# A change to a kernel

A Trainium2 kernel in raw Bass. Each change is traced through the code before it is run; then its result is given, and at the end why.

## The inputs

The reference program's inputs, by name, type and shape:

~~~text
x: float32 [2, 1024, 640]
ctx_768: float32 [2, 2048, 384]
L0_xattn_Wq: float32 [640, 640]
L0_xattn_Wk: float32 [384, 640]
L0_xattn_Wv: float32 [384, 640]
L0_xattn_Wq_ca: float32 [4, 640]
L0_xattn_Wk_ca: float32 [384, 640]
L0_xattn_Wv_ca: float32 [384, 640]
L0_xattn_Wout: float32 [640, 640]
L0_xattn_b_out: float32 [640]
~~~

## The kernel

This version passes the check below. Parts that the changes do not touch are left out, as marked.

~~~python
from contextlib import ExitStack
from dataclasses import dataclass
from typing import Callable
import concourse.bass as bass
from concourse import mybir
import numpy as np
F32 = mybir.dt.float32
F32R = mybir.dt.float32r
ALU = mybir.AluOpType
ACT = mybir.ActivationFunctionType
AX = mybir.AxisListType.X
P = 128
B, SQ, HID = 2, 1024, 640
SKV, CD, NT = 2048, 384, 4
SK = SKV - NT
NH = 8
D = HID // NH
# ... lines 18 to 24 stand in the diff
LASTK = SK - (KT - 1) * P
ST = SQ // P
G = B * NH
DA = D + 1
LO_A = P - D
LO_B = D - LO_A
SHIFT = D + LO_B
RING = 5
MAX_FROM = 6
PB = 4
PF = 3
NA = 3
MXN = ST * SKV // CH
STEPS = MXN + 1
PHASE = 512
FIRST_PIECES = (2, 3, 2, 3, 3, 2, 3, 3, 2, 3, 3, 3)
# ... lines 41 to 47 stand in the diff
    return np.linspace(0, CD - 1, SQ).astype(np.int64)
def token_row(h):
    return 32 * (h % 4) + 16 * (h // 4)
def quarter(h):
    return slice(32 * (h % 4), 32 * (h % 4 + 1))
def products(a, b):
    return ((a[0], b[0]), (a[0], b[1]), (a[1], b[0]))
@dataclass
class Stage:
    sync: Callable
    gpsimd: Callable
    scalar: Callable
    vector: Callable
    tensor: Callable
# ... lines 62 to 64 left out
    def sb(self, name, shape, dt=F32):
        return self.stack.enter_context(self.nc.sbuf_tensor(name, shape, dt))
# ... lines 67 to 78 left out
    def sem(self, name):
        return self.sems.enter_context(self.nc.semaphore(name))
class Heads:
    def __init__(self, s, spare, spare2, b1, eye, mrow):
        sb, sem = s.sb, s.sem
        self.a = [sb(f"a{r}", [P, SKV + SQ], F32R) for r in range(2)]
        self.b = [sb("b0", [P, SKV + SQ], F32R), b1]
# ... lines 86 to 98 left out
        self.o_raw = [spare2[0:DA, 0:SQ], spare[0:DA, 0:SQ]]
        self.den = [None, sb("den1", [P, ST])]
        self.rden = [None, sb("rden1", [P, ST])]
        self.rbc = spare[0:D, SQ:2 * SQ]
# ... lines 103 to 107 left out
        self.s_full, self.e_done, self.ph_done = sem("at_s_full"), sem("at_exp"), sem("at_ph")
# ... lines 109 to 112 left out
    def second(self, s):
        s.align("small_pad")
        self.a.append(s.sb("a2", [P, SKV + SQ], F32R))
# ... lines 116 to 119 left out
    def queries_a(self, g):
        return self.a[g % NA][:, SKV:SKV + SQ]
    def keys_b(self, g):
        return self.b[g % 2][:, 0:SKV]
    def queries_b(self, g):
        return self.b[g % 2][:, SKV:SKV + SQ]
# ... lines 126 to 159 left out
    def score_piece(self, pe, mx_ps, g, k):
        n = g * STEPS + k
        to = mx_ps[n % 2]
# ... lines 163 to 166 left out
        if k < MXN:
            qt, c = divmod(k, SKV // CH)
            w = min(CH, SK - c * CH)
            pe.matmul(to[:, 0:w], self.queries_a(g)[:, qt * P:(qt + 1) * P], self.keys_a(g)[:, c * CH:c * CH + w],
                      start=True, stop=True).then_inc(self.mx_full, 1)
        else:
# ... lines 173 to 175 left out
            pe.matmul(to[0:ST, 0:P], self.mneg[:, g % 2, :], self.eye[:], start=True, stop=True
                      ).then_inc(self.mx_full, 1)
    def max_piece(self, dve, mx_ps, g, k):
        n = g * STEPS + k
        at = mx_ps[n % 2]
        dve.wait_ge(self.mx_full, n + 1)
        if k < MXN:
            qt, c = divmod(k, SKV // CH)
# ... lines 184 to 198 left out
    def spread(self, eng, scratch, g):
# ... lines 200 to 209 left out
        eng.dma_start(self.rbc[:, None, :], scratch["rden"][None, g:g + 1, :].to_broadcast([D, 1, SQ])
# ... lines 211 to 221 left out
def project(nc, outer, kept, w, d, scratch):
    NS = SKV // CH
    NQ = SQ // CH
    with ExitStack() as stack:
        s = Scope(nc, stack, outer.sems)
# ... lines 227 to 242 left out
        ring_out = [outer.sem(f"pj_ring_out{i}") for i in range(RING)]
        v_out = [outer.sem(f"pj_v_out{i}") for i in range(2)]
# ... lines 245 to 255 left out
        n_k = KC * HID
# ... lines 257 to 321 left out
        def sync(sp):
# ... lines 323 to 329 left out
            for b in range(B):
                nr = ns = 0
                for n, (kind, c, m) in enumerate(jobs):
# ... lines 333 to 343 left out
                    if kind in "kq":
                        hi, lo = ring[nr % RING]
                        to = scratch["kh"], scratch["kl"]
                        if kind == "q":
                            to = scratch["qh"], scratch["ql"]
                        at = (bass.ds(b * HID + m * P, P), slice(c * CH, (c + 1) * CH))
                        sp.wait_ge(hi_done, b * NSP + ns + 1)
                        sp.dma_start(to[0][at], hi[:].bitcast(F32)).then_inc(ring_out[nr % RING], 16)
                        sp.wait_ge(done, b * NJ + n + 1 + 8)
                        sp.dma_start(to[1][at], lo[:].bitcast(F32)).then_inc(ring_out[nr % RING], 16)
# ... lines 354 to 356 left out
                    if kind == "v" and m[0] == CH // P - 1:
# ... lines 358 to 362 left out
                        for i, to in enumerate((scratch["vh"], scratch["vl"])):
                            sp.dma_start(to[some, :, at:at + CH // P * DA].rearrange("h p n -> p h n"),
                                         v_t[:, i, u].rearrange("p h t d -> p h (t d)")
                                         ).then_inc(v_out[u], 16)
        def scalar(act):
# ... lines 368 to 371 left out
            def split_ctx(b, c):
                act.wait_ge(ctx_in[c % 2], (b * (NS // 2) + c // 2 + c % 2) * 16)
                act.wait_ge(full, b * NJ + read_ctx(c - 2))
                act.activation(ctx_s[c % 2][0][:], ctx_f[c % 2][:, 0], ACT.Copy).then_inc(ctx_hi, 1)
            def split_x(b, q):
# ... lines 377 to 381 left out
                act.activation(x_s[0][:], x_f[:, 0], ACT.Copy).then_inc(x_hi, 1)
# ... lines 383 to 389 left out
            for k in range(KC):
                act.wait_ge(ctx0_in[k], 16)
                act.activation(ctx_s[0][0][:, k, :], ctx_f[0][:, 0, k, :], ACT.Copy).then_inc(ctx0_hi, 1)
                act.wait_ge(wk_in[k], 16)
                act.activation(w["wk"][0][:, k, :], stages[0][1][:, k, :], ACT.Copy).then_inc(wk_hi, 1)
            def split_w(n):
                name, stage = stages[n]
                act.wait_ge(w_in[n], 16)
                act.activation(w[name][0][:], stage, ACT.Copy).then_inc(w_hi, 1)
# ... lines 399 to 401 left out
            for b in range(B):
                nr = 0
                for n, (kind, c, m) in enumerate(jobs):
# ... lines 405 to 423 left out
                    if kind == "v":
# ... lines 425 to 430 left out
                        act.activation(v_pair[0][:, u, :, t, 0:D],
                                       banks[n % 8][:, 0:HALF].rearrange("p (h d) -> p h d", d=D), ACT.Copy
                                       ).then_inc(hi_done, 1)
                    elif kind == "u":
                        if b == 0 and c == 0:
                            act.wait_ge(marks_in, 16)
                        dst = u_all[:, bass.ds(b * SQ + c * CH, CH)]
                        act.activation(dst, banks[n % 8][:], ACT.Identity, bias=marks[:, 2:3], scale=marks[:, 0:1]
                                       ).then_inc(hi_done, 1)
                    else:
                        act.wait_ge(ring_out[nr % RING], (b * (NR // RING) + nr // RING + 1) * 32)
                        act.activation(ring[nr % RING][0][:], banks[n % 8][:], ACT.Copy).then_inc(hi_done, 1)
                        nr += 1
        def vector(dve):
            def split_ctx(b, c):
                dve.wait_ge(ctx_hi, b * NS + c)
                hi, lo = ctx_s[c % 2]
                dve.tensor_tensor(lo[:], ctx_f[c % 2][:, 0], hi[:].bitcast(F32), ALU.subtract).then_inc(ctx_lo, 1)
            def split_x(b, q):
                dve.wait_ge(x_hi, b * NQ + q + 1)
                hi, lo = x_s
                dve.tensor_tensor(lo[:], x_f[:, 0], hi[:].bitcast(F32), ALU.subtract).then_inc(x_lo, 1)
# ... lines 453 to 462 left out
            for k in range(KC):
                hi, lo = ctx_s[0]
                dve.wait_ge(ctx0_hi, k + 1)
                dve.tensor_tensor(lo[:, k, :], ctx_f[0][:, 0, k, :], hi[:, k, :].bitcast(F32),
                                  ALU.subtract).then_inc(ctx0_lo, 1)
                hi, lo = w["wk"]
                dve.wait_ge(wk_hi, k + 1)
                dve.tensor_tensor(lo[:, k, :], stages[0][1][:, k, :], hi[:, k, :].bitcast(F32),
                                  ALU.subtract).then_inc(wk_lo, 1)
            def split_w(n):
                name, stage = stages[n]
                dve.wait_ge(w_hi, n)
                dve.tensor_tensor(w[name][1][:], stage, w[name][0][:].bitcast(F32),
                                  ALU.subtract).then_inc(w_lo, 1)
# ... lines 477 to 479 left out
            for b in range(B):
                nr = ns = 0
                for n, (kind, c, m) in enumerate(jobs):
# ... lines 483 to 505 left out
                    if kind == "v":
                        t, u = m
                        at = (slice(None), u, slice(None), t, slice(0, D))
                        dve.tensor_tensor(v_pair[1][at], bank[:, 0:HALF].rearrange("p (h d) -> p h d", d=D),
                                          v_pair[0][at].bitcast(F32), ALU.subtract).then_inc(done, 1)
                    elif kind == "u":
                        if b == 0 and c == 0:
                            dve.wait_ge(marks_in, 16)
                        dst = u_all[:, bass.ds(b * SQ + c * CH, CH)]
                        dve.scalar_tensor_tensor(out=dst, in0=bank[:], scalar=marks[:, 1:2], in1=dst.bitcast(F32),
                                                 op0=ALU.mult, op1=ALU.add).then_inc(done, 1)
                    else:
                        hi, lo = ring[nr % RING]
                        dve.tensor_tensor(lo[:], bank[:], hi[:].bitcast(F32), ALU.subtract).then_inc(done, 1)
                        nr += 1
                    ns += 1
        def tensor(pe):
            def first_keys():
                for k in range(KC):
                    for i, (a, y) in enumerate(products(w["wk"], ctx_s[0])):
# ... lines 526 to 532 left out
                        for m in range(MC):
                            mm = pe.matmul(banks[m][:], a[:, k, m * P:(m + 1) * P], y[:, k, :],
                                           start=k == 0 and i == 0, stop=k == KC - 1 and i == 2)
                            if k == KC - 1 and i == 2:
                                mm.then_inc(full, 1)
            pe.sem_inc(done, 8)
            pe.sem_inc(full, NJ)
            for b in range(B):
                for n, (kind, c, m) in enumerate(jobs):
# ... lines 542 to 553 left out
                    if kind == "m":
# ... lines 555 to 559 left out
                        pe.matmul(bank[:], ca[quarter(h), at:at + (P - 1) * KC + 1:KC],
                                  u_all[quarter(h), bass.ds(b * SQ + u * CH, CH)], start=True, stop=True
# ... lines 562 to 564 left out
                    mm = None
                    for k in range(nk):
                        if kind == "k":
                            pairs = [(a[:, k, m * P:(m + 1) * P], y[:, k, :])
                                     for a, y in products(w["wk"], ctx_s[c % 2])]
                            to = bank[:]
                        elif kind == "v":
                            t, u = m
                            pairs = [(a[:, k, t * P:(t + 1) * P], y[:, k, u * HALF:(u + 1) * HALF])
                                     for a, y in products(ctx_s[c % 2], w["wv"])]
                            to = bank[:, 0:HALF]
                        elif kind == "q":
                            pairs = [(a[:, k, m * P:(m + 1) * P], y[:, k, :]) for a, y in products(w["wq"], x_s)]
                            to = bank[:]
                        else:
                            pairs = [(a[:, k, :], y[:, k, :]) for a, y in products(w["wqca"], x_s)]
                            to = bank[:]
                        for i, (a, y) in enumerate(pairs):
                            mm = pe.matmul(to, a, y, start=k == 0 and i == 0, stop=k == nk - 1 and i == 2)
                    mm.then_inc(full, 1)
        def written(eng):
# ... lines 586 to 590 left out
        def evicted(pe, left):
            pe.wait_ge(done, B * NJ + 8 - left)
        return Stage(sync, gpsimd, scalar, vector, tensor), written, evicted
def spread_tokens(act, kept, to, b, h):
    at = (b * 2 + h // 4) * CD
    return act.activation(to[:, h * CD:(h + 1) * CD], kept["ca"][:, at:at + CD].bitcast(F32), ACT.Copy,
                          scale=kept["marks"][:, 5 + h % 4:6 + h % 4])
def shift_tokens(eng, kept, ca, b):
    for h in range(NH):
        r = token_row(h) + 3 * NT
# ... lines 601 to 603 left out
def tokens(nc, outer, kept, at, written, evicted, d, scratch):
    with ExitStack() as stack:
        s = Scope(nc, stack, outer.sems)
        wqT = kept["wqT"]
        wout = wqT
        wkca, wvca, caT, mask = kept["wkca"], kept["wvca"], kept["caT"], kept["mask"]
        s.align("heads_pad")
        ca = [s.sb("ca0", [P, NH * CD], F32R), kept["ca1"]]
        xn = [s.sb("xn0", [P, ST, NH, DA]), kept["xn1"]]
        s.align("xn0_pad")
        onehot_f = kept["ca_f"][:, 0:SQ]
# ... lines 615 to 622 stand in the diff
        s2 = s.sb("s2", [P, B, KC, HT])
        t2 = s.sb("t2", [P, B, KC * NH])
        r2 = s.sb("r2", [P, B, KC * NH])
        f_ps = [s.psum(f"f_ps{i}", [P, CH]) for i in range(2)]
        s_ps = [s.psum(f"s_ps{i}", [P, 2, CH]) for i in range(2)]
        acc_t = [s.psum(f"acc_t_ps{i}", [P, CH]) for i in range(2)]
        acc_ps = [a[0:DA, 0:CD] for a in acc_t]
        t_ps = [a[:, CD:CD + KC * (HT + 2)].rearrange("p (c n) -> p c n", c=KC) for a in acc_t]
        wqT_in, wout_in = kept["wqT_in"], s.sem("tk_wout_in")
        tok_full, tok_done, bd_done = s.sem("tk_tok_full"), s.sem("tk_tok"), s.sem("tk_bd")
        wk2_in, wk2_full, wk2_done = s.sem("tk_wk2_in"), s.sem("tk_wk2_full"), s.sem("tk_wk2")
        vw_full, vw_hi, vw_done = s.sem("tk_vw_full"), s.sem("tk_vw_hi"), s.sem("tk_vw")
        ca0_done = s.sem("tk_ca0")
        pairs = ST // 2
        xn_in = [[s.sem(f"tk_xn_in{j}") for j in range(pairs)], kept["xn1_in"]]
        oh_in, oh_done, eye_in = s.sem("tk_onehot_in"), s.sem("tk_onehot"), s.sem("tk_eye_in")
        ntop_in = kept["ntop_in"]
# ... lines 640 to 645 stand in the diff
        spans = []
        for c in range(KC):
            q = np.flatnonzero(idx // P == c)
            lo, hi = int(q[0]), int(q[-1]) + 1
            cuts = [lo, CH, hi] if lo < CH < hi else [lo, hi]
            spans += [(c, a, z) for a, z in zip(cuts, cuts[1:])]
        order = (1, 0)
        heads = [(b, h) for b in order for h in range(NH)]
        rows = lambda a: a.rearrange("(m p) n -> p m n", p=P)
        def maxima(k):
            k -= MAX_FROM * pairs
# ... lines 657 to 659 left out
        def sync(sp):
            xv = d["x_ones"].rearrange("b (t p) (h d) -> b p t h d", p=P, d=DA)
            def values(b):
                for t in range(ST):
                    sp.dma_start(xn[b][:, t], xv[b, :, t]).then_inc(xn_in[b][t // 2], 16)
            written(sp)
# ... lines 666 to 668 left out
            sp.dma_start(wout[:], rows(d["wout"])).then_inc(wout_in, 16)
            at.load_a(sp, scratch, 0)
            values(0)
            sp.wait_ge(kept["ca_lo"], 1)
            sp.dma_start(onehot_f, d["onehot"]).then_inc(oh_in, 16)
            sp.wait_ge(at.kb_ones, 1)
            at.load_b(sp, scratch, 0)
            at.load_v(sp, scratch, 0)
            at.load_a(sp, scratch, 1)
            sp.wait_ge(ca0_done, NH)
            shift_tokens(sp, kept, ca[0], 0)
# ... lines 680 to 685 stand in the diff
            pool.wait_ge(at.one_done, 1)
            pool.wait_ge(eye_in, 16)
            pool.tensor_tensor(at.eye[:], eye_f[:], at.one[:].to_broadcast([P, P]), ALU.mult).then_inc(at.eye_done, 1)
            pool.wait_ge(oh_in, 16)
            pool.tensor_tensor(onehot[:], onehot_f, at.one[:].to_broadcast([P, SQ]), ALU.mult).then_inc(oh_done, 1)
        def scalar(act):
            def raw_out(n):
                act.wait_ge(pv_done, (n + 1) * pairs)
                if n >= 2:
                    act.wait_ge(t_full, n - 1)
                act.activation(raw[n % 2][:], acc_ps[n % 2], ACT.Copy).then_inc(raw_done, 1)
            def exp2(i):
# ... lines 698 to 713 stand in the diff
                    act.wait_ge(s_full, k + 1)
                    if k >= 3:
                        act.wait_ge(pv_done, k - 2)
                    act.activation(p1[k % 3][:], s_ps[k % 2][:, :, 0:CD], ACT.Exp,
                                   scale=SCALE).then_inc(e_done, 1)
                    if j == 1 and n:
                        raw_out(n - 1)
                    if n in (2, 3):
                        spread_tokens(act, kept, ca[0], 0, (n - 2) * pairs + j).then_inc(ca0_done, 1)
                if n == NH:
# ... lines 724 to 735 stand in the diff
                steps[0] += 1
                ins.then_inc(step, 1)
                dve.wait_ge(step, steps[0])
            def fold(n):
                b, h = heads[n]
                dve.wait_ge(t_full, n + 1)
                chained(dve.reciprocal(rden[:, n % 2, :], t_ps[n % 2][:, :, HT]))
                for c in range(KC):
                    r = rden[:, n % 2, c:c + 1]
                    if h == 0:
                        chained(dve.tensor_scalar(s2[:, b, c, :], t_ps[n % 2][:, c, 0:HT], r, None, ALU.mult))
                    else:
                        chained(dve.scalar_tensor_tensor(out=s2[:, b, c, :], in0=t_ps[n % 2][:, c, 0:HT], scalar=r,
                                                         in1=s2[:, b, c, :], op0=ALU.mult, op1=ALU.add))
            def center(b):
                v = s2[:, b].rearrange("p c (h t) -> p (c h) t", t=NT)
                chained(dve.tensor_reduce(t2[:, b, :], v, AX, ALU.max))
                dve.tensor_tensor(v, v, t2[:, b, :, None].to_broadcast([P, KC * NH, NT]),
                                  ALU.subtract).then_inc(d2_done, 1)
            def weigh(i, b):
                v = s2[:, b].rearrange("p c (h t) -> p (c h) t", t=NT)
                dve.wait_ge(e2_done, i + 1)
                chained(dve.tensor_reduce(t2[:, b, :], v, AX, ALU.add))
                chained(dve.reciprocal(r2[:, b, :], t2[:, b, :]))
                by = r2[:, b, :].rearrange("p (c h) -> p c h", c=KC)[:, :, :, None].to_broadcast([P, KC, NH, NT])
# ... lines 761 to 774 stand in the diff
                                ).then_inc(tok_done, 1)
            dve.wait_ge(kept["small_in"], 64)
            dve.wait_ge(tok_done, 2)
            for i in range(2):
# ... lines 779 to 785 stand in the diff
            for b in range(B):
                dve.tensor_copy(kept["wk2"][0:D, b, :, 0:HT],
                                f_ps[0][0:D, :].rearrange("p (h b n) -> p b h n", h=NH, b=B)[:, b]
                                ).then_inc(wk2_done, 1)
            for k in range(len(heads) * pairs):
                n, j = divmod(k, pairs)
                for m in maxima(k):
                    at.max_piece(dve, f_ps, 0, m)
                    if m == MXN - 1:
                        at.top(dve, 0)
                if n and j == 2:
                    fold(n - 1)
                    if n == NH:
                        center(order[0])
                    if n == NH + 1:
                        weigh(0, order[0])
# ... lines 802 to 811 stand in the diff
                    pe.wait_ge(kept["small_in"], 64)
                i, m = divmod(group, MC)
                wt = (wkca, wvca)[i]
                for c in range(KC):
                    mm = pe.matmul(f_ps[i][:, m * B * NT:(m + 1) * B * NT], wt[:, c, m * P:(m + 1) * P],
                                   caT[:, c, :], start=c == 0, stop=c == KC - 1)
                if m == MC - 1:
# ... lines 819 to 846 stand in the diff
            def scores(k):
                n, j = divmod(k, pairs)
                b, h = heads[n]
                if j == 0:
                    pe.wait_ge(ntop_in[b][h], 16)
                if k < 2:
                    evicted(pe, 4 - 2 * k)
                else:
                    pe.wait_ge(e_done, k - 1)
                for t in range(2):
                    st = 2 * j + t
                    mm = pe.matmul(s_ps[k % 2][:, t, 0:CD],
                                   kept["u"][:, b * SQ + st * P:b * SQ + (st + 1) * P],
                                   ca[b][:, h * CD:(h + 1) * CD], start=True, stop=True)
                mm.then_inc(s_full, 1)
            def token_scores(n):
                b, h = heads[n]
# ... lines 864 to 866 left out
                for c in range(KC):
                    mm = pe.matmul(t_ps[n % 2][:, c, :], raw[n % 2][:, c * P:(c + 1) * P],
                                   kept["wk2"][:, b, h, :], start=True, stop=True)
                mm.then_inc(t_full, 1)
            total = len(heads) * pairs
            scores(0)
            for k in range(total):
                n, j = divmod(k, pairs)
                b, h = heads[n]
                if k + 1 < total:
                    scores(k + 1)
                if n == 0 or (b == 0 and h == 0):
                    pe.wait_ge(xn_in[b][j], 32)
                pe.wait_ge(e_done, k + 1)
                if k == 0:
                    evicted(pe, 0)
# ... lines 883 to 885 left out
                for t in range(2):
                    mm = pe.matmul(acc_ps[n % 2], xn[b][:, 2 * j + t, h, :], p1[k % 3][:, t, :],
                                   start=j == 0 and t == 0, stop=j == pairs - 1 and t == 1)
                mm.then_inc(pv_done, 1)
                for m in maxima(k):
                    if m == 0:
                        pe.wait_ge(wk2_done, B)
                    at.score_piece(pe, f_ps, 0, m)
                for group in FOLD_AT.get(k, ()):
                    fold_tokens(group)
                if k == 5:
                    fold_keys()
                if j == 2 and n:
# ... lines 899 to 916 stand in the diff
    g, t = divmod(n + EARLY, KT)
# ... lines 918 to 925 stand in the diff
        v_s, o_raw = at.v_s, at.o_raw
        wout_f = kept["ca_f"][:].rearrange("p (m n) -> p m n", m=MC)
        prob = kept["probs"]
        s.align("v1_pad")
        prob_hi = s.sb("prob_hi", [P, PB, SQ], F32R)
        prob_lo = s.sb("prob_lo", [P, PB, SQ], F32R)
# ... lines 932 to 938 stand in the diff
        s_full, e_done, ph_done, pv_done = at.s_full, at.e_done, at.ph_done, at.pv_done
        pl_dve, pl_pool = s.sem("at_pl_dve"), s.sem("at_pl_pool")
        wout_in, wout_hi, wout_lo = s.sem("at_wout_in"), s.sem("at_wout_hi"), s.sem("at_wout_lo")
        N = G * KT
        keys = lambda n: P if n % KT < KT - 1 else LASTK
        on_pool = [n % KT in POOL_T and n < N - KT for n in range(N)]
        def wait_low(eng, n):
# ... lines 946 to 949 left out
        def make_low(eng, n, sem):
            r = keys(n)
            eng.wait_ge(e_done, n + 1)
            eng.tensor_tensor(pl[n % PB][0:r, :], prob[n % PF][0:r, :], ph[n % PB][0:r, :].bitcast(F32),
                              ALU.subtract).then_inc(sem, 1)
        def sync(sp, prefetch):
            gathered(sp, B)
# ... lines 957 to 960 left out
            sp.dma_start(wout_f, d["wout"].rearrange("(m p) n -> p m n", p=P)).then_inc(wout_in, 16)
# ... lines 962 to 977 left out
        def gpsimd(pool):
            def split_wout(k):
                m, low = divmod(k, 2)
                hi, lo = wout
                if low:
                    pool.wait_ge(wout_hi, m + 1)
                    pool.tensor_tensor(lo[:, m, :], wout_f[:, m, :], hi[:, m, :].bitcast(F32),
                                       ALU.subtract).then_inc(wout_lo, 1)
                else:
                    pool.wait_ge(wout_in, 16)
                    pool.tensor_tensor(hi[:, m, :], wout_f[:, m, :], at.one[:].to_broadcast([P, HID]),
                                       ALU.mult).then_inc(wout_hi, 1)
            gathered(pool, B)
            at.fill_ones(pool, 1)
            pool.wait_ge(at.kb_ones, 2)
            for n in range(N):
                g, t = divmod(n, KT)
# ... lines 995 to 1001 left out
        def scalar(act):
            def exp(n, between=lambda: None):
# ... lines 1004 to 1007 left out
                act.activation(ph[n % PB][0:r, :], s_ps[n % 2][0:r, :], ACT.Exp, scale=SCALE
                               ).then_inc(ph_done, 1)
                between()
                if n >= PF:
                    wait_low(act, n - PF)
                act.activation(prob[n % PF][0:r, :], s_ps[n % 2][0:r, :], ACT.Exp, scale=SCALE
                               ).then_inc(e_done, 1)
            def take(g):
                act.wait_ge(pv_done, (g + 1) * KT)
                if g >= 2:
# ... lines 1018 to 1023 stand in the diff
                between = (lambda: take(g)) if t == KT - 1 else (lambda: None)
                if n + 2 < N:
                    exp(n + 2, between)
                else:
                    between()
        def vector(dve, early_split):
            def split(n):
# ... lines 1031 to 1033 left out
            for n in range(N):
                g, t = divmod(n, KT)
# ... lines 1036 to 1048 left out
        def tensor(pe):
            def scores(n, between):
                g, t = divmod(n, KT)
                r = keys(n)
                if t == 0:
                    at.a_loaded(pe, g)
                    pe.wait_ge(at.qkb_in[g % 2], (g // 2 + 1) * 64)
                    pe.wait_ge(at.neg_in[g % 2], (g // 2 + 1) * 16)
                if n >= 2:
                    pe.wait_ge(e_done, n - 1)
                for a, y, first in ((at.keys_a(g), at.queries_a(g), True), (at.keys_b(g), at.queries_b(g), False)):
                    rows = P if first else SHIFT + 1
                    for u in range(2):
                        mm = pe.matmul(s_ps[n % 2][0:r, u * CH:(u + 1) * CH], a[0:rows, t * P:t * P + r],
                                       y[0:rows, u * CH:(u + 1) * CH], start=first, stop=not first)
                    if first:
                        between()
                mm.then_inc(s_full, 1)
            def values(n, between):
                g, t = divmod(n, KT)
                r = keys(n)
                if t == 0:
                    pe.wait_ge(at.v_in[g % 2], (g // 2 + 1) * 32)
                    if g:
                        pe.wait_ge(at.o_act, g)
                pe.wait_ge(ph_done, n + 1)
                hi, lo = v_s[g % 2][:, 0], v_s[g % 2][:, 1]
                for m, (a, y) in enumerate(((hi, ph), (lo, ph), (hi, pl))):
                    if y is pl:
                        wait_low(pe, n)
                    for u in range(2):
                        mm = pe.matmul(o_ps[:, u * CH:(u + 1) * CH], a[0:r, t, :],
                                       y[n % PB][0:r, u * CH:(u + 1) * CH],
                                       start=t == 0 and m == 0, stop=t == KT - 1 and m == 2)
                    if m < 2:
# ... lines 1084 to 1094 stand in the diff
                    piece = todo.pop(0) if todo else None
# ... lines 1096 to 1106 stand in the diff
def output(nc, outer, kept, at, wout, d, scratch, out):
    with ExitStack() as stack:
        s = Scope(nc, stack, outer.sems)
        bias = kept["u_flat"][:, 0:HID]
        x_t = [kept["u_flat"][:, (1 + i) * HID:(2 + i) * HID] for i in range(2)]
        o_t = [a[:, 0:HID] for a in kept["probs"]]
        NO, NU, TU, NT_OUT = len(o_t), B * SQ // CH, CH // P, B * ST
        unit = lambda a: a[:, 0:MC * CH].rearrange("p (m n) -> p m n", m=MC)
        values = lambda p: at.v_s[p][:].rearrange("p i t d -> p (i t d)")
        whole = [unit(a) for a in (at.a[1], at.b[0], at.a[0], values(1))]
        high = [unit(a) for a in (at.a[2], values(0), at.b[1], at.prob_hi[:].rearrange("p i n -> p (i n)"))]
        hs_v = scratch["hs"].rearrange("(b m p) q -> b p m q", m=MC, p=P)
        halves = SQ // CH
        N, LAST = G * KT, NT_OUT - 1
# ... lines 1121 to 1126 left out
        def load_unit(sp, i):
            b, q = divmod(i, halves)
            sp.dma_start(whole[i].bitcast(F32), hs_v[b, :, :, q * CH:(q + 1) * CH]).then_inc(hs_in[i], 16)
        def load_x(eng, n):
            b, t = divmod(n, ST)
            eng.dma_start(x_t[n % 2], d["x"][b, t * P:(t + 1) * P, :]).then_inc(x_in[n % 2], 16)
        def prefetch(sp, i):
# ... lines 1134 to 1137 left out
            if i == 0:
                sp.dma_start(bias, d["bias"].to_broadcast([P, HID])).then_inc(bias_in, 16)
# ... lines 1140 to 1145 left out
        def low_part(dve, i, m):
            dve.wait_ge(hi[i], m + 1)
            dve.tensor_tensor(whole[i][:, m], whole[i][:, m].bitcast(F32), high[i][:, m].bitcast(F32),
                              ALU.subtract).then_inc(lo[i], 1)
        def early_split(dve, t):
# ... lines 1151 to 1155 left out
            if t >= first:
                i, m = divmod(t - first, MC)
# ... lines 1158 to 1179 left out
        def scalar(act):
            for n in range(NT_OUT):
                act.wait_ge(done, n + 1)
                rows, cols = slice(n * P, (n + 1) * P), slice(0, HALF if n == LAST else HID)
                act.dma_start(out[rows, cols], o_t[n % NO][:, cols]).then_inc(o_out[n % NO], 16)
# ... lines 1185 to 1187 left out
                if i:
# ... lines 1189 to 1191 left out
                    act.activation(high[i], whole[i].bitcast(F32), ACT.Copy).then_inc(hi[i], MC)
            act.wait_ge(done, NT_OUT + 1)
            act.dma_start(out[LAST * P:(LAST + 1) * P, HALF:HID], o_t[LAST % NO][:, HALF:HID]
# ... lines 1195 to 1197 left out
        def vector(dve):
            at.invert(dve, G - 1)
            for n in range(NT_OUT):
# ... lines 1201 to 1205 left out
                ps = at.wide[SLOTS[n % 4]]
                if n < LAST:
                    dve.tensor_tensor(u(o_t[n % NO]), ps[:, :, 0:HALF], u(x_t[n % 2]), ALU.add).then_inc(done, 1)
                else:
                    dve.tensor_tensor(o_t[n % NO][:, 0:HALF], ps[:, 0, 0:HALF], x_t[n % 2][:, 0:HALF], ALU.add
                                      ).then_inc(done, 1)
                    dve.wait_ge(full, n + 2)
                    dve.tensor_tensor(o_t[n % NO][:, HALF:HID], ps[:, 1, 0:HALF], x_t[n % 2][:, HALF:HID], ALU.add
# ... lines 1214 to 1218 left out
        def tensor(pe):
            for n in range(NT_OUT):
                i, t = divmod(n, TU)
                b, q = divmod(n, ST)
                ps = at.wide[SLOTS[n % 4]]
                if n == 0:
                    pe.wait_ge(at.mx_done, G * STEPS)
                elif n < 3:
                    pe.wait_ge(at.e_done, N - 2 + n)
# ... lines 1228 to 1234 left out
                tokens_of = slice(t * P, (t + 1) * P)
                for us in ((0, 1),) if n < LAST else ((0,), (1,)):
                    for m in range(MC):
                        for k, (a, y) in enumerate(products((high[i], whole[i]), wout)):
                            for u in us:
                                pe.matmul(ps[:, u, 0:HALF], a[:, m, tokens_of], y[:, m, u * HALF:(u + 1) * HALF],
                                          start=m == 0 and k == 0, stop=False)
                    for u in us:
                        mm = pe.matmul(ps[:, u, 0:HALF], kept["p2g"][:, b, q * P:(q + 1) * P],
                                       kept["vw"][:, b, u * HALF:(u + 1) * HALF], start=False, stop=True)
                    mm.then_inc(full, 1)
        return Stage(sync, gpsimd, scalar, vector, tensor), prefetch, early_split
def program(nc, d, out):
    dram = lambda name, shape: nc.dram_tensor(name, shape, F32, kind="Internal").ap()
    scratch = {
        "kh": dram("k_hi_d", [B * HID, SKV]), "kl": dram("k_lo_d", [B * HID, SKV]),
        "qh": dram("q_hi_d", [B * HID, SQ]), "ql": dram("q_lo_d", [B * HID, SQ]),
        "vh": dram("v_hi_d", [G, P, KT * DA]), "vl": dram("v_lo_d", [G, P, KT * DA]), "hs": dram("heads_d", [B * HID, SQ]), "rden": dram("rden_d", [G, SQ]),
    }
    with ExitStack() as stack:
# ... lines 1255 to 1257 left out
        u = s.place_before("u", [P, B * SQ], F32R)
        u_flat = s.sb("u_place", [P, B * SQ])
        ca_raw, ca = s.place_row(("ca_raw", [P, B * 2 * CD], F32), ("ca", [P, B * 2 * CD], F32R))
        ca_f = s.sb("ca_f", [P, MC * HID])
        n_x, n_k, n_p = ST * NH * DA, KC * HID, 2 * CD
        n_c, n_m = KC * B * NT, MC * NH
        _, eye = s.place_row(("x_f_used", [P, n_k + n_c + n_m + CD], F32), ("eye", [P, P], F32R))
        x_f = s.sb("x_f", [P, 1, MC, CH])
        kept = {
            "u": u, "u_flat": u_flat, "ca_f": ca_f, "ca_raw": ca_raw, "ca": ca,
            "marks": marks, "ntop": ntop,
            "ca_in": s.sem("ca_in"), "ca_lo": s.sem("ca_lo"),
            "x_f": x_f,
            "small_in": s.sem("small_in"),
# ... lines 1272 to 1274 left out
        wq_store = s.place_before("wq_store", [P, 2, MC, HID], F32R)
        wq_flat = s.sb("wq_place", [P, 2 * MC * HID])
        kept["ca1"] = s.place_before("ca1", [P, NH * CD], F32R)
        probs = s.sb("probs", [P, PF, SQ])
        assert PF * SQ == NH * CD
# ... lines 1280 to 1289 left out
        kept["wqT"] = s.place_before("wqT", [P, MC, HID])
        b1 = s.place_before("b1", [P, SKV + SQ], F32R)
        s.sb("wqT_place", [P, MC * HID])
# ... lines 1293 to 1298 left out
        with ExitStack() as inner:
            ws = Scope(nc, inner, stack)
            pair = lambda n, k, c: (ws.sb(f"{n}_hi", [P, k, c], F32R), ws.sb(f"{n}_lo", [P, k, c], F32R))
            ring = [(ws.sb(f"out_hi{i}", [P, CH], F32R), ws.sb(f"out_lo{i}", [P, CH], F32R)) for i in range(RING)]
            v_t = ws.sb("v_t", [P, 2, 2, NH // 2, CH // P, DA])
            ws.align("v_t_pad")
            w = {"ring": ring, "v_t": v_t, "wq": (wq_store[:, 0], wq_store[:, 1]), "wk": pair("wk", KC, HID),
                 "wv": pair("wv", KC, HID), "wqca": (ws.sb("wqca_hi", [P, MC, P], F32R), wqca_lo)}
# ... lines 1307 to 1319 stand in the diff
            def _(sp):
                projecting.sync(sp)
                asking.sync(sp)
                attending.sync(sp, prefetch)
                ending.sync(sp)
            @block.gpsimd
            def _(pool):
                projecting.gpsimd(pool)
                asking.gpsimd(pool)
                attending.gpsimd(pool)
                ending.gpsimd(pool)
            @block.scalar
            def _(act):
                projecting.scalar(act)
                asking.scalar(act)
                attending.scalar(act)
                ending.scalar(act)
            @block.vector
            def _(dve):
                projecting.vector(dve)
                asking.vector(dve)
                attending.vector(dve, early_split)
                ending.vector(dve)
            @block.tensor
            def _(pe):
                projecting.tensor(pe)
                asking.tensor(pe)
                attending.tensor(pe)
                ending.tensor(pe)
def layouts(x, ctx, Wq, Wk, Wv, Wq_ca, Wk_ca, Wv_ca, Wout, b_out):
# ... lines 1350 to 1354 left out
    for h in range(NH):
        r = token_row(h)
        for i in range(3):
            wqca[h, :, r + i * NT:r + (i + 1) * NT] = Wq_ca[:, h * D:(h + 1) * D].T
            ca_rows[:, r + i * NT:r + (i + 1) * NT, h // 4, :] = ca
        low_u, low_ca = slice(r + 2 * NT, r + 3 * NT), slice(r + NT, r + 2 * NT)
        marks[low_u, 0], marks[low_u, 1], marks[r + 3 * NT, 2] = -1, 1, 1
# ... lines 1362 to 1366 left out
    frame = np.zeros((DA, B, NH, HT + 2), np.float32)
    frame[D, :, :, HT] = 1
    x_ones = np.ones((B, SQ, NH, DA), x.dtype)
    x_ones[:, :, :, 0:D] = x.reshape(B, SQ, NH, D)
    onehot = np.zeros((P, SQ), np.float32)
    onehot[gather_index() % P, np.arange(SQ)] = 1
    return {
        "x": x, "x_ones": x_ones.reshape(B, SQ, NH * DA), "xT": x.transpose(0, 2, 1), "ctxT": ctx.transpose(0, 2, 1),
        "wq": Wq, "wqT": Wq.T, "wk": Wk, "wv": Wv, "wkca": Wk_ca, "wvca": Wv_ca, "wout": Wout,
        "bias": b_out.reshape(1, HID), "caT": ca.transpose(2, 0, 1).reshape(CD, B * NT),
        "wqca": wqca.reshape(HID, P), "ca_rows": ca_rows.reshape(B, P, 2 * CD), "marks": marks,
        "mask": mask.reshape(HID, NH), "wk2_frame": frame, "onehot": onehot, "eye": np.eye(P, dtype=np.float32),
    }
def kernel(x, ctx_768, L0_xattn_Wq, L0_xattn_Wk, L0_xattn_Wv, L0_xattn_Wq_ca, L0_xattn_Wk_ca,
# ... lines 1381 to 1390 left out
    out = nc.dram_tensor("out", (B, SQ, HID), F32, kind="ExternalOutput").ap()
# ... lines 1392 to 1394 left out
~~~

## The check

Each version is built for the chip and then run in the instruction-level simulator with its race detector on. The run must end, and the outputs must be finite and agree with the reference within bounds. A version can fail by a data race, a semaphore race, a deadlock, NaN or inf, wrong values, a read of memory that it has not written, or a refusal by the build. The simulator fills memory that was never written with NaN and refuses most reads of bytes that still belong to an earlier tile.

## Change 1, to the kernel above

~~~diff
--- before.py
+++ after.py
@@ -18,7 +18,6 @@
 SCALE = float(D) ** -0.5
 MC, KC = HID // P, CD // P
 HT = NH * NT
-K3 = 3 * HT
 CH = 512
 HALF = HID // 2
 KT = SKV // P
@@ -41,7 +40,7 @@
 EARLY = 4
 POOL_T = (4, 9, 14)
 SPLIT_AT = 1
-SLOTS = (1, 0, 2, 3)
+SLOTS = (1, 2, 0, 3)
 FOLD_AT = {0: (0, 1, 2), 1: (3, 4, 5), 2: (6, 7), 3: (8, 9)}
 GROUPS_AT = {("q", 1): (0, 1, 2, 3, 4), ("k", 2): (0, 2, 4), ("v", 2): (1, 4, 7), ("k", 3): (1,)}
 def gather_index():
@@ -615,8 +614,8 @@
         onehot = s.sb("onehot", [P, SQ], F32R)
         p1 = [kept["p1_0"]] + [s.sb(f"p1_{i}", [P, 2, CD]) for i in (1, 2)]
         eye_f = s.sb("eye_f", [P, P])
-        p2 = s.sb("p2", [P, B, KC, 3, NH, NT], F32R)
-        bd = [s.sb("bd0", [P, MC, B, NH, NT]), s.sb("bd1", [P, MC, B, 3, NH, NT])]
+        p2 = s.sb("p2", [P, B, KC, 4, NH, NT], F32R)
+        bd = [s.sb("bd0", [P, MC, B, NH, NT]), s.sb("bd1", [P, MC, 2, B, NH, NT])]
         tok = [s.sb(f"tok{i}", [P, MC, B * NT]) for i in range(2)]
         raw = kept["raw"]
         rden = s.sb("tk_rden", [P, 2, KC])
@@ -640,6 +639,7 @@
         s_full, e_done, pv_done = s.sem("tk_s_full"), s.sem("tk_exp"), s.sem("tk_pv")
         raw_done, t_full = s.sem("tk_raw"), s.sem("tk_t_full")
         step = s.sem("tk_step")
+        p2_zero = s.sem("tk_p2_zero")
         d2_done, e2_done, p2_done = s.sem("tk_d2"), s.sem("tk_e2"), s.sem("tk_p2")
         g_full, g_done = s.sem("tk_g_full"), s.sem("tk_g_done")
         idx = gather_index()
@@ -680,6 +680,9 @@
             at.shift(sp, 0)
         def gpsimd(pool):
             written(pool)
+            for b in range(B):
+                pool.memset(p2[:, b, :, 3 * (1 - b)].bitcast(F32), 0.0).then_inc(p2_zero, 1)
+                pool.wait_ge(p2_zero, b + 1)
             at.fill_ones(pool, 0)
             pool.wait_ge(at.kb_ones, 1)
             pool.memset(at.one[:], 1.0).then_inc(at.one_done, 1)
@@ -698,16 +701,16 @@
                 b = order[i]
                 act.wait_ge(d2_done, i + 1)
                 act.activation(s2[:, b], s2[:, b], ACT.Exp, scale=SCALE).then_inc(e2_done, 1)
-            def vw_out(k):
-                b, u = divmod(k, 2)
-                act.wait_ge(vw_full, k + 1)
-                act.activation(kept["vw"][:, b, u * HALF:(u + 1) * HALF], f_ps[u][0:K3, 0:HALF],
-                               ACT.Copy).then_inc(vw_hi, 1)
-            def copy_gathered(i):
-                b = order[i]
-                act.wait_ge(g_full, i + 1)
-                act.activation(kept["p2g"][:, b, :], s_ps[b][0:K3].rearrange("p u n -> p (u n)"),
-                               ACT.Copy).then_inc(g_done, 1)
+            def vw_out(u):
+                act.wait_ge(vw_full, u + 1)
+                for b in range(B):
+                    act.activation(kept["vw"][:, b, u * HALF:(u + 1) * HALF], f_ps[u][:, 0:HALF], ACT.Copy
+                                   ).then_inc(vw_hi, 1)
+            def first_copy():
+                b = order[0]
+                act.wait_ge(g_full, 1)
+                act.activation(kept["p2g"][:, b, :], s_ps[b][:].rearrange("p u n -> p (u n)"), ACT.Copy
+                               ).then_inc(g_done, 1)
             for n, (b, h) in enumerate(heads):
                 for j in range(pairs):
                     k = n * pairs + j
@@ -724,12 +727,14 @@
                     exp2(0)
             raw_out(len(heads) - 1)
             vw_out(0)
-            copy_gathered(0)
+            first_copy()
+            exp2(1)
             vw_out(1)
-            exp2(1)
-            vw_out(2)
-            vw_out(3)
-            copy_gathered(1)
+        def last_copy(act):
+            b = order[-1]
+            act.wait_ge(g_full, B)
+            act.activation(kept["p2g"][:, b, :], s_ps[b][:].rearrange("p u n -> p (u n)"), ACT.Copy
+                           ).then_inc(g_done, 1)
         def vector(dve):
             steps = [0]
             def chained(ins):
@@ -761,14 +766,15 @@
                 w = s2[:, b].rearrange("p c (h t) -> p c h t", t=NT)
                 chained(dve.tensor_tensor(w, w, by, ALU.mult))
                 for r in range(2):
-                    chained(dve.tensor_copy(p2[:, b, :, r], w))
-                dve.tensor_tensor(p2[:, b, :, 2], w, p2[:, b, :, 0].bitcast(F32), ALU.subtract).then_inc(p2_done, 1)
-            def low_vw(k):
-                b, u = divmod(k, 2)
-                dve.wait_ge(vw_hi, k + 1)
-                to = kept["vw"][HT:2 * HT, b, u * HALF:(u + 1) * HALF]
-                dve.tensor_tensor(to, f_ps[u][HT:2 * HT, 0:HALF], to.bitcast(F32),
-                                  ALU.subtract).then_inc(vw_done, 1)
+                    chained(dve.tensor_copy(p2[:, b, :, b + r], w))
+                dve.tensor_tensor(p2[:, b, :, b + 2], w, p2[:, b, :, b].bitcast(F32), ALU.subtract).then_inc(p2_done, 1)
+            def low_vw(u):
+                cols = slice(u * HALF, (u + 1) * HALF)
+                for b in range(B):
+                    own, low = slice(b * HT, (b + 1) * HT), slice((b + 1) * HT, (b + 2) * HT)
+                    dve.wait_ge(vw_hi, B * u + b + 1)
+                    dve.tensor_tensor(kept["vw"][low, b, cols], f_ps[u][own, 0:HALF],
+                                      kept["vw"][own, b, cols].bitcast(F32), ALU.subtract).then_inc(vw_done, 1)
             for i in range(2):
                 dve.wait_ge(tok_full, i + 1)
                 dve.tensor_copy(tok[i][:], f_ps[i][:, 0:MC * B * NT].rearrange("p (m t) -> p m t", m=MC)
@@ -779,7 +785,7 @@
                 for b in range(B):
                     t = tok[i][:, :, None, b * NT:(b + 1) * NT].to_broadcast([P, MC, NH, NT])
                     own = mask[:, :, :, None].to_broadcast([P, MC, NH, NT])
-                    for to in [bd[0][:, :, b]] if i == 0 else [bd[1][:, :, b, r] for r in range(3)]:
+                    for to in [bd[0][:, :, b]] if i == 0 else [bd[1][:, :, r, b] for r in range(2)]:
                         dve.tensor_tensor(to, t, own, ALU.mult).then_inc(bd_done, 1)
             dve.wait_ge(wk2_full, 1)
             dve.wait_ge(wk2_in, 16)
@@ -802,10 +808,8 @@
             low_vw(0)
             fold(len(heads) - 1)
             center(order[1])
+            weigh(1, order[1])
             low_vw(1)
-            weigh(1, order[1])
-            low_vw(2)
-            low_vw(3)
         def tensor(pe):
             def fold_tokens(group):
                 if group == 0:
@@ -819,28 +823,28 @@
                     mm.then_inc(tok_full, 1)
             def fold_keys():
                 pe.wait_ge(wqT_in, 16)
-                pe.wait_ge(bd_done, 4 * B)
+                pe.wait_ge(bd_done, 3 * B)
                 for h in range(NH):
                     for m in range(MC):
                         mm = pe.matmul(f_ps[0][0:D, h * B * HT:(h + 1) * B * HT], wqT[:, m, h * D:(h + 1) * D],
                                        bd[0][:, m].rearrange("p b h t -> p (b h t)"),
                                        start=m == 0, stop=m == MC - 1)
                 mm.then_inc(wk2_full, 1)
-            def fold_values(b, u):
+            def fold_values(u):
                 pe.wait_ge(wout_in, 16)
-                if b:
-                    pe.wait_ge(vw_done, u + 1)
+                pe.wait_ge(bd_done, 3 * B)
                 for m in range(MC):
-                    own = bd[1][:, m, b].rearrange("p r h t -> p (r h t)")
-                    mm = pe.matmul(f_ps[u][0:K3, 0:HALF], own,
-                                   wout[:, m, u * HALF:(u + 1) * HALF], start=m == 0, stop=m == MC - 1)
+                    own = bd[1][:, m].rearrange("p r b h t -> p (r b h t)")
+                    mm = pe.matmul(f_ps[u][:, 0:HALF], own, wout[:, m, u * HALF:(u + 1) * HALF],
+                                   start=m == 0, stop=m == MC - 1)
                 mm.then_inc(vw_full, 1)
-            def gather(i):
-                b = order[i]
-                pe.wait_ge(p2_done, i + 1)
-                pe.wait_ge(e_done, total - 1 + (b == (total - 1) % 2))
+            def first_gather():
+                b = order[0]
+                pe.wait_ge(p2_zero, 2)
+                pe.wait_ge(p2_done, 1)
+                pe.wait_ge(e_done, total)
                 for c, a, z in spans:
-                    mm = pe.matmul(s_ps[b][0:K3, a // CH, a % CH:a % CH + z - a],
+                    mm = pe.matmul(s_ps[b][:, a // CH, a % CH:a % CH + z - a],
                                    p2[:, b, c].rearrange("p r h t -> p (r h t)"),
                                    onehot[:, a:z], start=True, stop=True)
                 mm.then_inc(g_full, 1)
@@ -899,18 +903,24 @@
                     token_scores(n - 1)
             pe.wait_ge(oh_done, 1)
             pe.wait_ge(at.mx_done, STEPS)
-            fold_values(0, 0)
+            fold_values(0)
             token_scores(len(heads) - 1)
-            gather(0)
-            fold_values(0, 1)
-            fold_values(1, 0)
-            fold_values(1, 1)
-            gather(1)
+            first_gather()
+            fold_values(1)
+        def last_gather(pe):
+            b = order[-1]
+            pe.wait_ge(p2_done, B)
+            pe.wait_ge(e_done, len(heads) * pairs)
+            for c, a, z in spans:
+                mm = pe.matmul(s_ps[b][:, a // CH, a % CH:a % CH + z - a],
+                               p2[:, b, c].rearrange("p r h t -> p (r h t)"),
+                               onehot[:, a:z], start=True, stop=True)
+            mm.then_inc(g_full, 1)
         def folded_values(pe):
             pe.wait_ge(vw_done, 2 * B)
         def gathered(eng, n):
             eng.wait_ge(g_done, n)
-        return Stage(sync, gpsimd, scalar, vector, tensor), folded_values, gathered
+        return Stage(sync, gpsimd, scalar, vector, tensor), (folded_values, gathered, last_gather, last_copy)
 def pieces(n):
     if n < KT - EARLY:
         return [(1, k) for k in range(sum(FIRST_PIECES[:n]), sum(FIRST_PIECES[:n + 1]))]
@@ -918,8 +928,9 @@
     each = MXN // KT
     rows = [None, (g, MXN)] if t == 0 and g < G else []
     return rows + ([(g + 1, each * t + k) for k in range(each)] if g + 1 < G else [])
-def attend(nc, outer, kept, at, wout, folded_values, gathered, d, scratch):
+def attend(nc, outer, kept, at, wout, tokens_end, d, scratch):
     assert sum(FIRST_PIECES) == MXN and len(FIRST_PIECES) == KT - EARLY
+    folded_values, gathered, last_gather, last_copy = tokens_end
     with ExitStack() as stack:
         s = Scope(nc, stack, outer.sems)
         at.second(s)
@@ -932,7 +943,7 @@
         at.prob_hi = prob_hi
         ph, pl = [prob_hi[:, i] for i in range(PB)], [prob_lo[:, i] for i in range(PB)]
         wide = [s.psum(f"at_ps{i}", [P, 2, CH]) for i in range(4)]
-        s_ps = [wide[i][:].rearrange("p u n -> p (u n)") for i in (0, 2)]
+        s_ps = [wide[i][:].rearrange("p u n -> p (u n)") for i in (2, 0)]
         mx_ps = [wide[1][:, i] for i in range(2)]
         o_ps = wide[3][0:DA].rearrange("p u n -> p (u n)")
         at.wide = wide
@@ -1018,6 +1029,7 @@
                     act.wait_ge(at.hs_out[g % 2], 16 * (g // 2))
                 act.activation(o_raw[g % 2][:], o_ps, ACT.Copy).then_inc(at.o_act, 1)
             exp(0)
+            last_copy(act)
             exp(1)
             for n in range(N):
                 g, t = divmod(n, KT)
@@ -1084,11 +1096,11 @@
                         between()
                 mm.then_inc(pv_done, 1)
             pe.wait_ge(at.kb_ones, 1)
+            gathered(pe, 1)
+            scores(0, lambda: None)
+            last_gather(pe)
             folded_values(pe)
-            scores(0, lambda: None)
-            gathered(pe, 1)
             scores(1, lambda: None)
-            gathered(pe, B)
             for n in range(N):
                 todo = pieces(n)
                 def between():
@@ -1096,11 +1108,12 @@
                     if piece:
                         at.score_piece(pe, mx_ps, *piece)
                 if n == 0:
-                    between()
-                    between()
+                    values(n, lambda: None)
+                    gathered(pe, B)
                 if n + 2 < N:
                     scores(n + 2, between)
-                values(n, between)
+                if n:
+                    values(n, between)
                 while todo:
                     between()
         return Stage(sync, gpsimd, scalar, vector, tensor)
@@ -1307,13 +1320,13 @@
             projecting, written, evicted = project(nc, s, kept, w, d, scratch)
         kept |= {
             "wk2": s.sb("wk2", [DA, B, NH, HT + 2]), "wk2_pad": s.align("wk2_pad"),
-            "vw": s.sb("vw", [K3, B, HID], F32R),
-            "p2g": s.sb("p2g", [K3, B, SQ], F32R),
+            "vw": s.sb("vw", [P, B, HID], F32R),
+            "p2g": s.sb("p2g", [P, B, SQ], F32R),
         }
         at = Heads(s, x_flat, x_hi_flat, b1, eye, mrow)
-        asking, folded_values, gathered = tokens(nc, s, kept, at, written, evicted, d, scratch)
+        asking, tokens_end = tokens(nc, s, kept, at, written, evicted, d, scratch)
         wout = w["wq"]
-        attending = attend(nc, s, kept, at, wout, folded_values, gathered, d, scratch)
+        attending = attend(nc, s, kept, at, wout, tokens_end, d, scratch)
         ending, prefetch, early_split = output(nc, s, kept, at, wout, d, scratch, out.rearrange("b s n -> (b s) n"))
         with nc.Block() as block:
             @block.sync
~~~

### Trace

1. Hunks in order.
- `K3` goes; `SLOTS` becomes (1, 2, 0, 3).
- `p2` gets 4 slots; `bd1` becomes [P, MC, 2, B, NH, NT].
- New semaphore `p2_zero`, with two gpsimd memsets of `p2`.
- ACT: `vw_out(u)`, `first_copy`, `last_copy`.
- DVE: `weigh` slots b..b+2; `low_vw(u)`; `bd` writes.
- PE: `bd_done` 3*B; `fold_values(u)`, `first_gather`, `last_gather`.
- attend: `s_ps` on wide 2 and 0; reordered start; `values(0)` ahead of `scores(2)`.
- `vw` and `p2g` have 128 partitions.

2. Do the rows pair correctly? `fold_values` flattens (r b h t): rows 0-31 are b0, 32-63 b1, 64-95 b0, 96-127 b1. For b=0, DVE puts the low part in `vw[32:64]`. `p2` slots 0 and 1 hold w, slot 2 holds w's low part and slot 3 holds zero. The products are hi·hi, hi·lo, lo·hi and zero times a finite row. For b=1, own is 32:64 and low is 64:96, slots 1, 2, 3 hold hi, hi, low, and slot 0 is zero. The same three products result. The memset index `3 * (1 - b)` gives 3 for b=0 and 0 for b=1. The algebra closes.

3. Is everything written? `f_ps[u][:, 0:HALF]` has 128 output rows (2*2*32), so the full copies read written PSUM. `vw` rows 96-127 are finite. The spans cover all 1024 columns. `p2` slots are three from DVE and one from gpsimd, disjoint. PE waits `p2_zero` 2 and `p2_done` 1 before the first gather and `p2_done` 2 before the last. The memset writes zeros through `.bitcast(F32)`, and zero has the same bits in both dtypes. The memset follows `written(pool)`, whose body is left out; sync writes `xn[0]` behind the same function.

4. Are the operands legal? `low_vw` reads PSUM and SBUF inputs at partition 32b and writes at 32(b+1), 32 rows each. Only one input is PSUM, and the two inputs share a start quadrant. The Trainium skill's vector page tracks input and output start quadrants separately and names no hang for one SBUF input. Space: `p2` grows by 768 bytes per partition, `bd1` shrinks by 1280. No growth.

5. Counts. `bd_done`: i=0 gives 2, i=1 gives 4, total 6 = 3*B. `vw_hi`: two per u, total 4; waits are 1, 2, 3, 4. `vw_done` reaches 4 = 2*B. `g_done` is 1 from `first_copy` and 2 from `last_copy`, both on ACT. `e2_done` 2 comes from `exp2(1)`.

6. Deadlock in the tokens tail? PE issues `fold_values(0)`, `token_scores(15)`, `first_gather`, `fold_values(1)`. ACT runs `raw_out(15)`, `vw_out(0)`, `first_copy`, `exp2(1)`, `vw_out(1)`. DVE runs `low_vw(0)`, `fold(15)`, `center`, `weigh(1)`, `low_vw(1)`. Each wait is met by an earlier item on the other queue: `fold(15)` needs `t_full` 16, which needs `raw_done`; `weigh(1)` needs `exp2(1)`, which needs `center`. No cycle.

7. Two readers of one PSUM bank? `vw_out(0)` makes two activations over `f_ps[0][:, 0:HALF]`, b=0 then b=1. DVE waits only `vw_hi` 1 for b=0 and then reads `f_ps[0][0:32, 0:HALF]`. The second activation can be reading that bank and quadrant at that moment. The same holds for u=1 and `vw_hi` 3. The Trainium skill's PSUM page says that ScalarE and VectorE reads of one bank × quadrant collide on the chip. The removed code had one copy per wait, and ACT could return to that bank only after `vw_done`. For memory ordering it is read against read: the values do not change by order, and the ACT writes are to `vw[:, 1]` while DVE reads `vw[:, 0]`. Whether the simulator reports overlapping reads is not shown. This stays open as the main risk.

8. PSUM handover to attend. With the printed sizes, `f_ps` has banks 0-1, `s_ps[0]` 2-3, `s_ps[1]` 4-5 and `acc_t` 6-7. These are wide 0, 1, 2, 3. `order=(1, 0)`, so the first gather is in `s_ps[1]`. `gathered(pe, 1)` precedes `scores(0)` into wide 2. The last gather goes to banks 2-3 after `e_done` 64. `folded_values` waits `vw_done` 4 before `scores(1)` writes banks 0-1. `values(0)` writes banks 6-7; `fold(15)` read `t_ps` before `p2_done` 2, which `last_gather` waited for. Maxima pieces in wide 1 come after `gathered(pe, B)`. These close.

9. SBUF handover: `last_gather` can now run after `exp(0)`. Tokens offsets: `ca0` 0-12288, `xn0` to 33024, `onehot` 33280-37376, `p1` to 43520, `eye_f` to 44032, `p2` to 47104. Attend: `a2` to 12288; the second value tile, from its [2, KT, DA] use, to 22656; `prob_hi` to 39040; `prob_lo` to 55424 (its line and the alignment are partly unseen). `exp(0)` writes `prob_hi` slot 0, 22656-26752, over `xn0`, whose readers ended at `pv_done`. `onehot` lies under slots 2-3, written by `exp(2)` and `exp(3)` after ACT waited `g_full` 2. `p2` lies under `prob_lo` slot 1, written after `e_done` 2, which follows `last_copy`. `make_low(0)` ends at 43136, below `p2`. Loads of `a2` wait `gathered(sp, B)`. Closed on these figures.

10. Deadlock in attend? ACT: `exp(0)`, `last_copy`, `exp(1)`. PE: `scores(0)`, `last_gather`, `scores(1)`, `values(0)`. `scores(0)` needs group 0's loads, which the tokens sync part issues with `at.shift(sp, 0)` before `gathered(sp, B)`. `values(0)` waits for the low part before any maxima piece is issued. If DVE took its pieces first this would hang; those lines are left out. At n=12, `pieces` has four entries including None, and PE issues only three before `wait_low`. The fourth comes in `while todo`, so DVE already has to make the low part before at least the last piece. That favours low first.

11. Output. `SLOTS[1]`=2 with `e_done` N-1 covers the even score N-2 in wide 2. `SLOTS[2]`=0 with `e_done` N covers N-1 in wide 0. `SLOTS[0]`=1 waits all of `mx_done`. Closed.

12. Weighing. Values, counts and both handovers close. The riskiest move is the last gather behind `scores(0)`, closed by `act.wait_ge(g_full, B)` ahead of `exp(1)`. The remaining exposure is step 7's overlapping ACT and DVE reads, a conflict only if the detector counts read against read, and the unseen DVE order in step 10. The forecast leans to a pass, with a bank conflict as the alternative.

Verdict before the run: it passes the check (chance of passing: 60 in 100).

### Result

The version failed with a data race.

~~~text
PsumBankConflict: PSUM bank conflict (core 0): DVE READ(f_ps0) and the earlier Activation READ(f_ps0) both use PSUM bank 0, partitions 0-31, and nothing orders them: the earlier instruction is Activation instruction #251 and engine DVE is only synchronized with Activation instructions through #250.
Prior Instruction I-1689 : ACT Activation out=[dt.float32r@vw_set+640:[[1280, 128], [1, 320]]] in=[dt.float32@f_ps0_set:[[512, 128], [1, 320]], 0, 1, 0] func=ActivationFunctionType.Copy  update:S[tk_vw_hi]++1
Current Instruction I-3815 : DVE TensorTensor wait:S[tk_vw_hi]>=1 out=[dt.float32r@vw_set+40960:[[1280, 32], [1, 320]]] in=[dt.float32@f_ps0_set:[[512, 32], [1, 320]], dt.float32@vw_set:[[1280, 32], [1, 320]]] op=AluOpType.subtract  update:S[tk_vw]++1
~~~

## Trying a fix

Step 7 found it: `low_vw(0)` at b=0 waits `tk_vw_hi` 1, Activation #250, while #251, the b=1 copy, still reads `f_ps0`, bank 0, partitions 0-31. The detector counts read against read. DVE must wait for both copies; u=1 has the same slip at count 3.

~~~diff
--- before.py
+++ after.py
@@ -773,5 +773,5 @@
                 for b in range(B):
                     own, low = slice(b * HT, (b + 1) * HT), slice((b + 1) * HT, (b + 2) * HT)
-                    dve.wait_ge(vw_hi, B * u + b + 1)
+                    dve.wait_ge(vw_hi, B * (u + 1))
                     dve.tensor_tensor(kept["vw"][low, b, cols], f_ps[u][own, 0:HALF],
                                       kept["vw"][own, b, cols].bitcast(F32), ALU.subtract).then_inc(vw_done, 1)
~~~

DVE now waits for 2 at u=0 and 4 at u=1, so both Activation copies of a bank end before `low_vw` reads it. `vw_out(u)` issues its two copies together and waits for nothing from `low_vw`, so no cycle arises; `vw_done` still reaches 4. No space changes. What remains is a fault the first one hid: the left-out DVE order that `values(0)` needs before any maxima piece. A pass is more likely than not. Chance of passing: 73 in 100.

The patched version passed the check.

The run confirms that the wait for both copies closes the conflict and that no other fault stops the check; the version was not run on a chip. The patch cures: it gives up only the overlap of the b=0 subtraction with the b=1 copy, which was the fault. The forecast's "What remains is a fault the first one hid" is false: the run showed none, and that left-out order was a guess.

## Why change 1 failed

The deciding rule is in the Trainium skill's PSUM page: two engines may not use one bank × quadrant at once, reads against reads included. Before the change each `vw_hi` value stood for the one copy of what its bank then held, so the wait covered it. If such reads overlap on a chip, that page measures `PSUM_COLLISION`, with mostly wrong data for the readers.

The trace in hindsight. Step 7 had the exact pair and cited the rule. It then weakened the finding with "For memory ordering it is read against read" and "Whether the simulator reports overlapping reads is not shown", and step 12 leaned to a pass. Its "the values do not change by order" holds only for reads that do not collide.

Step 7's account of the old protection was right: ACT's next read of that bank, in `vw_out(2)`, needed `vw_full` 3, which PE gave only after `pe.wait_ge(vw_done, u + 1)`.

The piece count in step 10 recounts correctly. The deadlock that step 10 left open did not occur in the patched version, which leaves those attend lines unchanged.

To carry over. When one PSUM copy becomes several, check that each copy is ordered before or after every access by another engine to the same bank and quadrant, even if both sides only read.
